# A change to a kernel

A Trainium2 kernel in Tile for eight cores. Each change is traced through the code before it is run; then its result is given, and at the end why.

## The inputs

From the reference program:

~~~python
kernel_name = 'mk_flamingo_gated_d1_seqx_r4_3a1bd9'
~~~

The reference program's inputs, by name, type and shape, before any split over the cores:

~~~text
x: bfloat16 [16, 256, 256]
ctx_1024: bfloat16 [16, 77, 256]
g_xattn: bfloat16 [1]
g_ffn: bfloat16 [1]
L0_xattn_gamma_media: bfloat16 [256]
L0_xattn_beta_media: bfloat16 [256]
L0_xattn_gamma_lat: bfloat16 [256]
L0_xattn_beta_lat: bfloat16 [256]
L0_xattn_Wq: bfloat16 [256, 1024]
L0_xattn_bq: bfloat16 [1024]
L0_xattn_Wkv: bfloat16 [256, 2048]
L0_xattn_bkv: bfloat16 [2048]
L0_xattn_Wo: bfloat16 [1024, 256]
L0_xattn_bo: bfloat16 [256]
L0_ffn_router_weight: bfloat16 [8, 256]
L0_ffn_correction_bias: bfloat16 [8]
L0_ffn_w_gate: bfloat16 [8, 256, 128]
L0_ffn_w_up: bfloat16 [8, 256, 128]
L0_ffn_w_down: bfloat16 [8, 128, 256]
L0_ffn_sw_gate: bfloat16 [256, 128]
L0_ffn_sw_up: bfloat16 [256, 128]
L0_ffn_sw_down: bfloat16 [128, 256]
~~~

## The kernel

This version passes the check below.

~~~python
import concourse.bass as bass
from concourse import mybir
from concourse.masks import make_identity
from concourse.libnrt import PhysicalAddress, get_dma_mask_from_physical, logical_to_physical_core_id
BF = mybir.dt.bfloat16
F32 = mybir.dt.float32
U32 = mybir.dt.uint32
ALU = mybir.AluOpType
ACTF = mybir.ActivationFunctionType
AX = mybir.AxisListType
ENG = mybir.EngineType
EPS = 1e-5
SCALE = 128.0 ** -0.5
NL = 77
NK = 333
KW = (128, 128, 77)
def input_shard_spec():
    return {
        "x": (("core_a", "core_b", "hbm"), None, None),
        "ctx_1024": (("core_a", "core_b", "hbm"), None, None),
    }
def kernel(tc, ins, outs):
    nc = tc.nc
    out = outs[0]
    p = "L0_xattn_"
    f = "L0_ffn_"
    with tc.sbuf_pool(name="const", bufs=1) as cp, tc.sbuf_pool(name="work", bufs=2) as wp, \
            tc.psum_pool(name="pA", bufs=2) as pA, tc.psum_pool(name="pP", bufs=3) as pP, \
            tc.psum_pool(name="pO", bufs=1) as pO, \
            tc.manual_schedule(engines={ENG.PE, ENG.Activation, ENG.DVE, ENG.SP}):
        xt = [cp.tile([128, 2, 256], BF, name=f"xt{b}") for b in range(2)]
        ct = cp.tile([NL, 2, 256], BF, name="ct")
        xv = ins["x"].rearrange("b (t p) d -> b p t d", p=128)
        RA = cp.tile([8, 128], BF, name="RA")
        RB = cp.tile([24, 128], BF, name="RB")
        wq = [cp.tile([128, 2, 512], BF, name=f"wq{i}") for i in range(2)]
        wk = [cp.tile([128, 2, 512], BF, name=f"wk{i}") for i in range(2)]
        wv = cp.tile([128, 2, 1024], BF, name="wv")
        wo = cp.tile([128, 8, 256], BF, name="wo")
        bo = cp.tile([128, 256], BF, name="bo")
        g2 = cp.tile([128, 2], BF, name="g2")
        rw = cp.tile([8, 256], BF, name="rw")
        cb = cp.tile([128, 8], BF, name="cb")
        wg = cp.tile([128, 8, 2, 128], BF, name="wg")
        wu = cp.tile([128, 8, 2, 128], BF, name="wu")
        wd = cp.tile([128, 8, 256], BF, name="wd")
        wgs = cp.tile([128, 1, 2, 128], BF, name="wgs")
        wus = cp.tile([128, 1, 2, 128], BF, name="wus")
        wds = cp.tile([128, 1, 256], BF, name="wds")
        wqv = ins[p + "Wq"].rearrange("(c p) n -> p c n", p=128)
        wkvv = ins[p + "Wkv"].rearrange("(c p) n -> p c n", p=128)
        def rows(n):
            return ins[p + n].rearrange("(r c) -> r c", c=128)
        S = nc.sync.dma_start
        A = nc.scalar.dma_start
        S(out=xt[0][:], in_=xv[0])
        A(out=ct[:], in_=ins["ctx_1024"].rearrange("b p d -> p b d"))
        S(out=RA[4:6, :], in_=rows("gamma_lat"))
        A(out=RA[6:8, :], in_=rows("beta_lat"))
        S(out=RA[0:2, :], in_=rows("gamma_media"))
        A(out=RA[2:4, :], in_=rows("beta_media"))
        S(out=xt[1][:], in_=xv[1])
        S(out=wk[0][:], in_=wkvv[:, :, 0:512])
        A(out=RB[0:8, :], in_=rows("bq"))
        S(out=wq[0][:], in_=wqv[:, :, 0:512])
        A(out=RB[8:24, :], in_=rows("bkv"))
        S(out=wv[:], in_=wkvv[:, :, 1024:2048])
        S(out=wk[1][:], in_=wkvv[:, :, 512:1024])
        S(out=wq[1][:], in_=wqv[:, :, 512:1024])
        late = {
            0: [(wo[:], ins[p + "Wo"].rearrange("(h p) d -> p h d", p=128))],
            1: [(g2[:, 0:1], ins["g_xattn"][:].partition_broadcast(128)),
                (g2[:, 1:2], ins["g_ffn"][:].partition_broadcast(128)),
                (bo[:], ins[p + "bo"][:].partition_broadcast(128)),
                (rw[:], ins[f + "router_weight"][:]),
                (cb[:], ins[f + "correction_bias"][:].partition_broadcast(128))],
            3: [(wg[:], ins[f + "w_gate"].rearrange("e (p c) i -> p e c i", c=2))],
            5: [(wu[:], ins[f + "w_up"].rearrange("e (p c) i -> p e c i", c=2))],
            7: [(wd[:], ins[f + "w_down"].rearrange("e i d -> i e d"))],
            8: [(wgs[:, 0], ins[f + "sw_gate"].rearrange("(p c) i -> p c i", c=2)),
                (wus[:, 0], ins[f + "sw_up"].rearrange("(p c) i -> p c i", c=2)),
                (wds[:, 0], ins[f + "sw_down"][:])],
        }
        ident = cp.tile([128, 128], BF, name="ident")
        mh = cp.tile([128, 4], F32, name="mh")
        nc.gpsimd.memset(mh[:], -0.5)
        make_identity(nc, ident[:])
        io8 = cp.tile([128, 8], F32, name="io8")
        nc.gpsimd.iota(io8[:], pattern=[[1, 8]], base=0, channel_multiplier=0,
                       allow_small_or_imprecise_dtypes=True)
        zz = cp.tile([128, 512], BF, name="zz")
        nc.vector.memset(zz[:], 0.0)
        pw = pA.tile([128, 2, 512], F32, name="pw", tag="A")
        for i in range(10):
            nc.tensor.matmul(pw[:, i % 2], lhsT=zz[:, 0:128], rhs=zz[:], start=True, stop=True)
        warm = cp.tile([128, 4], F32, name="warm")
        nc.scalar.activation(warm[:], zz[:, 0:4], ACTF.Sqrt)
        kvT = [[cp.tile([128, NK], BF, name=f"kvT{b}_{c}") for c in range(2)] for b in range(2)]
        cvA = cp.tile([128, 8], F32, name="cvA")
        cvB = cp.tile([128, 24], F32, name="cvB")
        bqs = cp.tile([128, 8], F32, name="bqs")
        bvb = cp.tile([128, 8], BF, name="bvb")
        def stats(srcs, ns):
            k = len(srcs)
            st = wp.tile([128, k, 6], F32, name="st", tag=f"st{k}")
            mv = wp.tile([128, k, 2], F32, name="mv", tag=f"mv{k}")
            for i, (s_, n) in enumerate(zip(srcs, ns)):
                nc.vector.bn_stats(st[:n, i], s_)
                nc.vector.bn_aggr(mv[:n, i], st[:n, i])
            return mv
        lnst = {}
        def ln_stats(b, fast=False):
            mv = stats([xt[b][:, 0], xt[b][:, 1]], [128, 128])
            mvc = stats([ct[:, b]], [NL])
            rs = wp.tile([128, 3], F32, name="rs", tag="rs")
            nc.vector.tensor_scalar(rs[:, 0:2], mv[:, :, 1], 1.0 + EPS, EPS * EPS, op0=ALU.mult, op1=ALU.add)
            nc.vector.tensor_scalar(rs[:, 2:3], mh[:, 2:3], 0.0, 1.0, op0=ALU.mult, op1=ALU.add)
            nc.vector.tensor_scalar(rs[:NL, 2:3], mvc[:NL, 0, 1:2], EPS, None, op0=ALU.add)
            if fast:
                nc.scalar.activation(rs[:], rs[:], ACTF.Sqrt)
                nc.scalar.activation(warm[:], mh[:], ACTF.Exp)
                nc.vector.reciprocal(rs[:], rs[:])
            else:
                nc.gpsimd.tensor_tensor(rs[:], rs[:], mh[:, 0:3], op=ALU.pow)
            lnst[b] = (mv, mvc, rs)
        def ln_norm(b):
            mv, mvc, rs = lnst[b]
            xls = []
            for i in range(2):
                xl = wp.tile([128, 256], BF, name="xl", tag="xl")
                nc.vector.tensor_scalar(xl[:], xt[b][:, i], mv[:, i, 0:1], rs[:, i:i + 1],
                                        op0=ALU.subtract, op1=ALU.mult)
                xls.append(xl)
            cl = wp.tile([NL, 256], BF, name="cl", tag="cl")
            nc.vector.tensor_scalar(cl[:], ct[:, b], mvc[:NL, 0, 0:1], rs[:NL, 2:3],
                                    op0=ALU.subtract, op1=ALU.mult)
            lnst["x", b] = (xls, cl)
        def ln_tr(b):
            xls, cl = lnst["x", b]
            pts = [pP.tile([128, NK], BF, name=f"ptx{c}", tag="P") for c in range(2)]
            for i in range(2):
                for c in range(2):
                    nc.tensor.transpose(pts[c][:, i * 128:(i + 1) * 128], xls[i][:, c * 128:(c + 1) * 128], ident[:])
            for c in range(2):
                nc.tensor.transpose(pts[c][:, 256:NK], cl[:, c * 128:(c + 1) * 128], ident[0:NL, 0:NL])
            for o, n_, lo in ((0, 256, 4), (256, NL, 0)):
                nc.scalar.activation(kvT[b][0][:, o:o + n_], pts[0][:, o:o + n_], ACTF.Identity,
                                     bias=cvA[:, lo + 2:lo + 3], scale=cvA[:, lo:lo + 1])
                nc.vector.tensor_scalar(kvT[b][1][:, o:o + n_], pts[1][:, o:o + n_], cvA[:, lo + 1:lo + 2],
                                        cvA[:, lo + 3:lo + 4], op0=ALU.mult, op1=ALU.add)
        ln_stats(0, True)
        pr = pP.tile([128, 8], BF, name="pr", tag="P")
        nc.tensor.transpose(pr[:], RA[:], ident[0:8, 0:8])
        nc.vector.tensor_copy(cvA[:], pr[:])
        ln_norm(0)
        ln_tr(0)
        pr = pP.tile([128, 24], BF, name="prb", tag="P")
        nc.tensor.transpose(pr[:], RB[:], ident[0:24, 0:24])
        nc.vector.tensor_copy(cvB[:], pr[:])
        nc.vector.tensor_scalar(bqs[:], cvB[:, 0:8], SCALE, None, op0=ALU.mult)
        qT = [cp.tile([128, 256], BF, name=f"qT{i}") for i in range(16)]
        kT = [cp.tile([128, NK], BF, name=f"kT{i}") for i in range(16)]
        v = [[cp.tile([128, 1024], BF, name=f"v{b}_{k}") for k in range(3)] for b in range(2)]
        def proj_k(i):
            b, h = divmod(i, 8)
            w, o = wk[h // 4], (h % 4) * 128
            ps = pP.tile([128, NK], F32, name="psk", tag="P")
            for c in range(2):
                nc.tensor.matmul(ps[:], lhsT=w[:, c, o:o + 128], rhs=kvT[b][c][:], start=(c == 0), stop=(c == 1))
            nc.vector.tensor_copy(kT[i][:], ps[:])
        def proj_q(i):
            b, h = divmod(i, 8)
            w, o = wq[h // 4], (h % 4) * 128
            ps = pP.tile([128, 256], F32, name="psq", tag="P")
            for c in range(2):
                nc.tensor.matmul(ps[:], lhsT=w[:, c, o:o + 128], rhs=kvT[b][c][:, 0:256],
                                 start=(c == 0), stop=(c == 1))
            nc.scalar.activation(qT[i][:], ps[:], ACTF.Identity, bias=bqs[:, h:h + 1], scale=SCALE)
        def proj_v(b, k, n, dve):
            n_ = KW[k]
            ps = pP.tile([128, 512], F32, name="psv", tag="P")
            for c in range(2):
                nc.tensor.matmul(ps[:n_], lhsT=kvT[b][c][:, k * 128:k * 128 + n_],
                                 rhs=wv[:, c, n * 512:(n + 1) * 512], start=(c == 0), stop=(c == 1))
            (nc.vector.tensor_copy if dve else nc.scalar.copy)(v[b][k][:n_, n * 512:(n + 1) * 512], ps[:n_])
        oT = [cp.tile([128, 256], BF, name=f"oT{i}") for i in range(16)]
        P4 = [cp.tile([128, 2, 384], BF, name=f"P{i}") for i in range(4)]
        aT4 = [cp.tile([128, 6, 128], BF, name=f"aT{i}") for i in range(4)]
        for t_ in P4:
            nc.gpsimd.memset(t_[:, :, NK:384], 0.0)
        sims, nms = {}, {}
        def sim(i):
            ps = pA.tile([128, 2, 512], F32, name="pss", tag="A")
            for qt in range(2):
                nc.tensor.matmul(ps[:, qt, 0:NK], lhsT=qT[i][:, qt * 128:(qt + 1) * 128], rhs=kT[i][:],
                                 start=True, stop=True)
            nm = wp.tile([128, 2], F32, name="nm", tag="nm", bufs=4)
            nc.vector.tensor_reduce(nm[:], ps[:, :, 0:NK], axis=AX.X, op=ALU.max, negate=True)
            sims[i], nms[i] = ps, nm
        sums = {}
        def expo(i):
            ps, nm, P = sims[i], nms[i], P4[i % 4]
            sm = wp.tile([128, 2], F32, name="sm", tag="sm", bufs=4)
            for qt in range(2):
                nc.scalar.activation(P[:, qt, 0:NK], ps[:, qt, 0:NK], ACTF.Exp, bias=nm[:, qt:qt + 1],
                                     accum_out=sm[:, qt:qt + 1])
            sums[i] = sm
        def trans(i):
            P, sm = P4[i % 4], sums[i]
            rc = wp.tile([128, 2], F32, name="rc", tag="rc", bufs=4)
            nc.vector.reciprocal(rc[:], sm[:])
            for qt in range(2):
                nc.vector.tensor_scalar(P[:, qt, 0:NK], P[:, qt, 0:NK], rc[:, qt:qt + 1], None, op0=ALU.mult)
            if i == 15:
                return
            nc.sync.dma_start_transpose(out=aT4[i % 4][:], in_=P[:].rearrange("p a k -> p (a k)"))
        def trans_pe(i):
            P = P4[i % 4]
            pt = pP.tile([128, 6, 128], BF, name="ptp", tag="P")
            for qt in range(2):
                for k in range(3):
                    nc.tensor.transpose(pt[:, qt * 3 + k], P[:, qt, k * 128:(k + 1) * 128], ident[:])
            nc.vector.tensor_copy(aT4[i % 4][:], pt[:])
        def av(i):
            b, h = divmod(i, 8)
            aT = aT4[i % 4][:].rearrange("p (a k) q -> p k a q", a=2)
            po = pO.tile([128, 256], F32, name="po", tag="O")
            for k in range(3):
                n_ = KW[k]
                nc.tensor.matmul(po[:].rearrange("p (a q) -> p a q", a=2), lhsT=v[b][k][:n_, h * 128:(h + 1) * 128],
                                 rhs=aT[:n_, k], start=(k == 0), stop=(k == 2))
            nc.scalar.copy(oT[i][:], po[:])
        tg = cp.tile([128, 2], F32, name="tg")
        rwT = cp.tile([128, 2, 8], BF, name="rwT")
        cbf = cp.tile([128, 8], F32, name="cbf")
        bot = cp.tile([128, 256], F32, name="bot")
        xb = [cp.tile([128, 2, 256], F32, name=f"xb{b}") for b in range(2)]
        x2 = [cp.tile([128, 2, 256], F32, name=f"x2{b}") for b in range(2)]
        ob = [cp.tile([128, 512], BF, name=f"ob{b}") for b in range(2)]
        every = [cp.tile([128, 8, n_], BF, name=f"every{g}") for g, n_ in enumerate((512, 256, 256))]
        M = {}
        def prep():
            nc.scalar.activation(tg[:], g2[:], ACTF.Tanh)
            nc.gpsimd.tensor_copy(cbf[:], cb[:])
            nc.gpsimd.tensor_copy(bvb[:], cvB[:, 16:24])
            pr2 = pP.tile([128, 2, 8], BF, name="pr2", tag="P")
            rwv = rw[:].rearrange("e (p c) -> e c p", c=2)
            for c in range(2):
                nc.tensor.transpose(pr2[:, c, :], rwv[:, c, :], ident[0:8, 0:8])
            nc.vector.tensor_copy(rwT[:], pr2[:])
        def fold_bias():
            pbv = pP.tile([128, 256], F32, name="pbv", tag="P")
            for h in range(8):
                nc.tensor.matmul(pbv[:], lhsT=bvb[:, h:h + 1].to_broadcast([128, 128]), rhs=wo[:, h, :],
                                 start=(h == 0), stop=(h == 7))
            nc.vector.tensor_tensor(bot[:], pbv[:], bo[:], op=ALU.add)
            nc.gpsimd.tensor_scalar(bot[:], bot[:], tg[:, 0:1], None, op0=ALU.mult)
            for b in range(2):
                for t in range(2):
                    nc.gpsimd.tensor_tensor(xb[b][:, t], xt[b][:, t], bot[:], op=ALU.add)
        def mid_wo(b, t, hs=range(8)):
            if 0 in hs:
                M["wo", b, t] = pP.tile([128, 256], F32, name="pwo", tag="P")
            po = M["wo", b, t]
            for h in hs:
                nc.tensor.matmul(po[:], lhsT=oT[b * 8 + h][:, t * 128:(t + 1) * 128], rhs=wo[:, h, :],
                                 start=(h == 0), stop=(h == 7))
            if 7 in hs:
                nc.vector.scalar_tensor_tensor(x2[b][:, t], po[:], tg[:, 0:1], xb[b][:, t],
                                               op0=ALU.mult, op1=ALU.add)
        def mid_stats(b):
            mv = stats([x2[b][:, 0], x2[b][:, 1]], [128, 128])
            rs = wp.tile([128, 3], F32, name="rs2", tag="rs")
            nc.vector.tensor_scalar(rs[:, 0:2], mv[:, :, 1], EPS, None, op0=ALU.add)
            nc.gpsimd.tensor_tensor(rs[:, 0:2], rs[:, 0:2], mh[:, 0:2], op=ALU.pow)
            M["s", b] = (mv, rs)
        def mid_norm(b):
            mv, rs = M["s", b]
            xls = []
            for i in range(2):
                xl = wp.tile([128, 256], BF, name="xl2", tag="xl")
                nc.vector.tensor_scalar(xl[:], x2[b][:, i], mv[:, i, 0:1], rs[:, i:i + 1],
                                        op0=ALU.subtract, op1=ALU.mult)
                xls.append(xl)
            M["xl", b] = xls
        def mid_tr(b):
            pt = pP.tile([128, 2, 256], BF, name="pt2", tag="P")
            for i in range(2):
                xlv = M["xl", b][i][:].rearrange("t (p c) -> t c p", c=2)
                for c in range(2):
                    nc.tensor.transpose(pt[:, c, i * 128:(i + 1) * 128], xlv[:, c, :], ident[:])
            xnT = wp.tile([128, 2, 256], BF, name="xnT", tag="xnT")
            nc.vector.tensor_copy(xnT[:], pt[:])
            M["xnT", b] = xnT
        def mid_logits(b):
            xnT = M["xnT", b]
            pl = pP.tile([128, 2, 8], F32, name="pl", tag="P")
            for t in range(2):
                for c in range(2):
                    nc.tensor.matmul(pl[:, t, :], lhsT=xnT[:, c, t * 128:(t + 1) * 128], rhs=rwT[:, c, :],
                                     start=(c == 0), stop=(c == 1))
            sg = wp.tile([128, 2, 8], F32, name="sg", tag="sg")
            nc.scalar.activation(sg[:], pl[:], ACTF.Tanh, scale=0.5)
            g = nc.vector
            g.tensor_scalar(sg[:], sg[:], 0.5, 0.5, op0=ALU.mult, op1=ALU.add)
            sc = wp.tile([128, 2, 8], F32, name="sc", tag="sc")
            g.tensor_tensor(sc[:], sg[:], cbf[:].unsqueeze(1).to_broadcast([128, 2, 8]), op=ALU.add)
            s4 = sc[:].rearrange("p t (g a c) -> p (t g) a c", g=2, a=2)
            mx = wp.tile([128, 4, 2], F32, name="mx", tag="mx")
            mn = wp.tile([128, 4, 2], F32, name="mn", tag="mn")
            g.tensor_tensor(mx[:], s4[:, :, :, 0], s4[:, :, :, 1], op=ALU.max)
            g.tensor_tensor(mn[:], s4[:, :, :, 0], s4[:, :, :, 1], op=ALU.min)
            t1 = wp.tile([128, 4], F32, name="t1", tag="t1")
            t2 = wp.tile([128, 4], F32, name="t2", tag="t2")
            t3 = wp.tile([128, 4], F32, name="t3", tag="t3")
            g.tensor_tensor(t1[:], mx[:, :, 0], mx[:, :, 1], op=ALU.max)
            g.tensor_tensor(t2[:], mx[:, :, 0], mx[:, :, 1], op=ALU.min)
            g.tensor_tensor(t3[:], mn[:, :, 0], mn[:, :, 1], op=ALU.max)
            g.tensor_tensor(t2[:], t2[:], t3[:], op=ALU.max)
            g.tensor_tensor(t1[:], t1[:], t2[:], op=ALU.add)
            gs = t1[:].rearrange("p (t g) -> p t g", g=2)
            gm = wp.tile([128, 2, 2], F32, name="gm", tag="gm")
            g.tensor_tensor(gm[:, :, 0], gs[:, :, 0], gs[:, :, 1], op=ALU.is_ge)
            g.tensor_tensor(gm[:, :, 1], gs[:, :, 0], gs[:, :, 1], op=ALU.is_lt)
            mk = wp.tile([128, 2, 8], F32, name="mk", tag="mk")
            g.tensor_tensor(mk[:].rearrange("p t (g e) -> p t g e", g=2),
                            sc[:].rearrange("p t (g e) -> p t g e", g=2),
                            gm[:].unsqueeze(3).to_broadcast([128, 2, 2, 4]), op=ALU.mult)
            M["mk", b] = (mk, sg)
        def mid_topk(b):
            mk, sg = M["mk", b]
            m8 = wp.tile([128, 2, 8], F32, name="m8", tag="m8")
            i8 = wp.tile([128, 2, 8], U32, name="i8", tag="i8")
            for t in range(2):
                nc.vector.max(m8[:, t], mk[:, t])
            for t in range(2):
                nc.vector.max_index(i8[:, t], m8[:, t], mk[:, t])
            oh = wp.tile([128, 2, 8], F32, name="oh", tag="oh")
            oh2 = wp.tile([128, 2, 8], F32, name="oh2", tag="oh2")
            iob = io8[:].unsqueeze(1).to_broadcast([128, 2, 8])
            nc.vector.tensor_tensor(oh[:], iob, i8[:, :, 0:1].to_broadcast([128, 2, 8]), op=ALU.is_equal)
            nc.vector.tensor_tensor(oh2[:], iob, i8[:, :, 1:2].to_broadcast([128, 2, 8]), op=ALU.is_equal)
            nc.vector.tensor_tensor(oh[:], oh[:], oh2[:], op=ALU.add)
            nc.vector.tensor_tensor(oh[:], oh[:], sg[:], op=ALU.mult)
            ws = wp.tile([128, 2], F32, name="ws", tag="ws")
            nc.vector.tensor_reduce(ws[:], oh[:], axis=AX.X, op=ALU.add)
            nc.vector.tensor_scalar(ws[:], ws[:], 1e-20, None, op0=ALU.add)
            nc.vector.reciprocal(ws[:], ws[:])
            cm = wp.tile([128, 2, 8], BF, name="cm", tag="cm")
            nc.vector.tensor_tensor(cm[:], oh[:], ws[:].unsqueeze(2).to_broadcast([128, 2, 8]), op=ALU.mult)
            M["cm", b] = cm
        def mid_comb(b):
            cm = M["cm", b]
            cB = wp.tile([128, 8, 256], BF, name="cB", tag="cB")
            for e0 in range(0, 8, 2):
                pc = pP.tile([128, 2, 256], F32, name="pc", tag="P")
                for j in range(2):
                    for t in range(2):
                        nc.tensor.matmul(pc[:, j, t * 128:(t + 1) * 128],
                                         lhsT=cm[:, t, e0 + j:e0 + j + 1].to_broadcast([128, 128]),
                                         rhs=ident[:], start=True, stop=True)
                nc.scalar.copy(cB[:, e0:e0 + 2], pc[:])
            M["cB", b] = cB
        def up(b, e0):
            xnT = M["xnT", b]
            sh = e0 == 8
            ne = 1 if sh else 2
            pg = pA.tile([128, 2, 2, 256], F32, name="pg", tag="A")
            for k, w in enumerate((wgs, wus) if sh else (wg, wu)):
                for j in range(ne):
                    for c in range(2):
                        nc.tensor.matmul(pg[:, k, j], lhsT=w[:, j if sh else e0 + j, c, :], rhs=xnT[:, c, :],
                                         start=(c == 0), stop=(c == 1))
            s = wp.tile([128, 2, 256], BF, name="s", tag="s")
            nc.scalar.activation(s[:, 0:ne], pg[:, 0, 0:ne], ACTF.Silu)
            su = wp.tile([128, 2, 256], BF, name="su", tag="su", bufs=6)
            nc.vector.tensor_tensor(su[:, 0:ne], s[:, 0:ne], pg[:, 1, 0:ne], op=ALU.mult)
            M["su", b, e0] = su
        def comb(b, e0):
            if e0 == 8:
                M["hs", b, 8] = M["su", b, 8]
                return
            hs = wp.tile([128, 2, 256], BF, name="hs", tag="hs", bufs=5)
            nc.vector.tensor_tensor(hs[:], M["su", b, e0][:], M["cB", b][:, e0:e0 + 2], op=ALU.mult)
            M["hs", b, e0] = hs
        def down(b, e0, ts=(0, 1)):
            if ("py", b) not in M:
                M["py", b] = [(pO, pP)[t].tile([128, 256], F32, name=f"py{t}", tag="OP"[t]) for t in range(2)]
            hs = M["hs", b, e0]
            ne = 1 if e0 == 8 else 2
            for t in ts:
                for j in range(ne):
                    nc.tensor.matmul(M["py", b][t][:], lhsT=hs[:, j, t * 128:(t + 1) * 128],
                                     rhs=wds[:, 0, :] if e0 == 8 else wd[:, e0 + j, :],
                                     start=(e0 == 8), stop=(e0 == 6 and j == 1))
        def final(b, t):
            nc.vector.scalar_tensor_tensor(ob[b][:, t * 256:(t + 1) * 256], M["py", b][t][:], tg[:, 1:2],
                                           x2[b][:, t], op0=ALU.mult, op1=ALU.add)
        ov = out.rearrange("(r b) (t p) d -> b p r t d", r=8, p=128)
        pieces = [(0, 0, 2), (1, 0, 1), (1, 1, 1)]
        def gather(g, cc):
            b, t0, nt = pieces[g]
            ev = every[g]
            recv = cc.sems[g]
            mine = ob[b][:, t0 * 256:(t0 + nt) * 256]
            for arm in tc.SwitchCoreId([ENG.Pool, ENG.SP], n=256):
                rank = arm.logical % 8
                first = arm.logical - rank
                def phys(r):
                    return logical_to_physical_core_id((first + r) % 128, arm.node_id_4, trn_type="TRN2")
                if rank:
                    dst = PhysicalAddress.from_phys(phys(0))
                    cc.remote_dma(ev[:, rank], mine, remote_sem=recv, pid=dst.pnc, routing_id=dst.rid,
                                  dma_engine_mask=get_dma_mask_from_physical(phys(rank), phys(0)))
                else:
                    if g == 0:
                        cc.wait_entry_barrier(synchronizes=[ev[:]])
                    n = sum(get_dma_mask_from_physical(phys(r), phys(0)).bit_count() for r in range(1, 8))
                    nc.sync.dma_start(out=ov[b, :, 0, t0:t0 + nt], in_=mine.rearrange("p (t d) -> p t d", t=nt))
                    cc.wait_inc(recv, n, acquire=[ev[:]])
                    for t in range(nt):
                        nc.sync.dma_start(out=ov[b, :, 1:8, t0 + t], in_=ev[:, 1:8, t * 256:(t + 1) * 256])
        proj_k(0)
        proj_q(0)
        proj_k(1)
        proj_q(1)
        sim(0)
        proj_k(2)
        proj_q(2)
        sim(1)
        extra = {
            0: [lambda: ln_stats(1)],
            1: [lambda: ln_norm(1)],
            2: [lambda: ln_tr(1)],
            4: [prep],
            6: [fold_bias],
            10: [lambda: mid_wo(0, 0)],
            11: [lambda: mid_wo(0, 1), lambda: mid_stats(0)],
            12: [lambda: mid_norm(0)],
            13: [lambda: mid_tr(0)],
            14: [lambda: mid_logits(0)],
            15: [lambda: mid_topk(0)],
        }
        for i in range(16):
            expo(i)
            if i + 3 < 16:
                proj_k(i + 3)
                proj_q(i + 3)
            if i < 12:
                m, k = divmod(i, 3)
                proj_v(m // 2, k, m % 2, i % 2 == 1)
            if i >= 2:
                av(i - 2)
            trans(i)
            if i + 2 < 16:
                sim(i + 2)
            for o_, i_ in late.get(i, ()):
                S(out=o_, in_=i_)
            for fn in extra.get(i, ()):
                fn()
        with tc.collective(replica_groups=[list(range(8))], shared_outs=[e[:] for e in every], sems=3) as cc:
            nc.scalar.activation(warm[:], mh[:], ACTF.Silu)
            up(0, 8)
            mid_wo(1, 0, range(6))
            mid_wo(1, 1, range(6))
            trans_pe(15)
            av(14)
            up(0, 0)
            mid_wo(1, 0, [6])
            mid_wo(1, 1, [6])
            av(15)
            mid_comb(0)
            mid_wo(1, 0, [7])
            mid_wo(1, 1, [7])
            mid_stats(1)
            up(0, 2)
            comb(0, 8)
            comb(0, 0)
            down(0, 8)
            down(0, 0)
            mid_norm(1)
            comb(0, 2)
            up(0, 4)
            mid_tr(1)
            down(0, 2)
            mid_logits(1)
            comb(0, 4)
            up(0, 6)
            down(0, 4)
            mid_topk(1)
            comb(0, 6)
            up(1, 8)
            down(0, 6)
            up(1, 0)
            mid_comb(1)
            final(0, 0)
            final(0, 1)
            gather(0, cc)
            comb(1, 8)
            comb(1, 0)
            up(1, 2)
            down(1, 8)
            comb(1, 2)
            up(1, 4)
            down(1, 0)
            comb(1, 4)
            up(1, 6)
            down(1, 2)
            down(1, 4)
            comb(1, 6)
            down(1, 6, (0,))
            final(1, 0)
            gather(1, cc)
            down(1, 6, (1,))
            final(1, 1)
            gather(2, cc)
~~~

## The check

Each version is built for the chip and then run in the instruction-level simulator with its race detector on. The run must end, and the outputs must be finite and agree with the reference within bounds. A version can fail by a data race, a semaphore race, a deadlock, NaN or inf, wrong values, a read of memory that it has not written, or a refusal by the build. The simulator fills memory that was never written with NaN and refuses most reads of bytes that still belong to an earlier tile. Tile gives a tile its slot at its first write; tiles of one tag take their slots in the order in which the code first writes them, while other ready work may be reordered; a deadlock over slots is found when the kernel is built. The race detector takes semaphore waits and drains, with what follows from them, as order. Queue order serves between TensorE's matmuls and transposes, except in the row-tile case below; on another engine it does not order a compute instruction's write after an earlier compute instruction's read, whatever the distance. It also counts as data races, when nothing orders them, two engines on one PSUM bank and 32-partition quadrant, reads included; two matmuls from different row tiles of one tiling mode into one bank and quadrant; and two Pool instructions in which different Q7 cores both read or both write the same 16 partitions, the cores being counted from each operand's start partition. A wait on an engine's compute instruction covers its earlier compute instructions. Most reads of SBUF or PSUM bytes last written under another tensor's name are refused, padding included.

## Change 1, to the kernel above

~~~diff
--- before.py
+++ after.py
@@ -123,16 +123,16 @@
             else:
                 nc.gpsimd.tensor_tensor(rs[:], rs[:], mh[:, 0:3], op=ALU.pow)
             lnst[b] = (mv, mvc, rs)
-        def ln_norm(b):
+        def ln_norm(b, eng):
             mv, mvc, rs = lnst[b]
             xls = []
             for i in range(2):
                 xl = wp.tile([128, 256], BF, name="xl", tag="xl")
-                nc.vector.tensor_scalar(xl[:], xt[b][:, i], mv[:, i, 0:1], rs[:, i:i + 1],
-                                        op0=ALU.subtract, op1=ALU.mult)
+                eng.tensor_scalar(xl[:], xt[b][:, i], mv[:, i, 0:1], rs[:, i:i + 1],
+                                  op0=ALU.subtract, op1=ALU.mult)
                 xls.append(xl)
             cl = wp.tile([NL, 256], BF, name="cl", tag="cl")
-            nc.vector.tensor_scalar(cl[:], ct[:, b], mvc[:NL, 0, 0:1], rs[:NL, 2:3],
+            eng.tensor_scalar(cl[:], ct[:, b], mvc[:NL, 0, 0:1], rs[:NL, 2:3],
                                     op0=ALU.subtract, op1=ALU.mult)
             lnst["x", b] = (xls, cl)
         def ln_tr(b):
@@ -152,7 +152,7 @@
         pr = pP.tile([128, 8], BF, name="pr", tag="P")
         nc.tensor.transpose(pr[:], RA[:], ident[0:8, 0:8])
         nc.vector.tensor_copy(cvA[:], pr[:])
-        ln_norm(0)
+        ln_norm(0, nc.vector)
         ln_tr(0)
         pr = pP.tile([128, 24], BF, name="prb", tag="P")
         nc.tensor.transpose(pr[:], RB[:], ident[0:24, 0:24])
@@ -183,12 +183,19 @@
                 nc.tensor.matmul(ps[:n_], lhsT=kvT[b][c][:, k * 128:k * 128 + n_],
                                  rhs=wv[:, c, n * 512:(n + 1) * 512], start=(c == 0), stop=(c == 1))
             (nc.vector.tensor_copy if dve else nc.scalar.copy)(v[b][k][:n_, n * 512:(n + 1) * 512], ps[:n_])
-        oT = [cp.tile([128, 256], BF, name=f"oT{i}") for i in range(16)]
+        dq = []
+        def dstep(n=1):
+            for _ in range(min(n, len(dq))):
+                dq.pop(0)()
+        GR = ((0, 4), (4, 4), (8, 4), (12, 2), (14, 2))
+        gof = {g0 + j: (g, j) for g, (g0, n_) in enumerate(GR) for j in range(n_)}
+        oG = [cp.tile([128, 2, n_ * 128], BF, name=f"oG{g}") for g, (_, n_) in enumerate(GR)]
+        oT = [cp.tile([128, 2 * n_, 128], BF, name=f"oT{g}") for g, (_, n_) in enumerate(GR)]
         P4 = [cp.tile([128, 2, 384], BF, name=f"P{i}") for i in range(4)]
         aT4 = [cp.tile([128, 6, 128], BF, name=f"aT{i}") for i in range(4)]
         for t_ in P4:
             nc.gpsimd.memset(t_[:, :, NK:384], 0.0)
-        sims, nms = {}, {}
+        sims, nms, sums = {}, {}, {}
         def sim(i):
             ps = pA.tile([128, 2, 512], F32, name="pss", tag="A")
             for qt in range(2):
@@ -196,24 +203,17 @@
                                  start=True, stop=True)
             nm = wp.tile([128, 2], F32, name="nm", tag="nm", bufs=4)
             nc.vector.tensor_reduce(nm[:], ps[:, :, 0:NK], axis=AX.X, op=ALU.max, negate=True)
+            dstep()
             sims[i], nms[i] = ps, nm
-        sums = {}
         def expo(i):
             ps, nm, P = sims[i], nms[i], P4[i % 4]
-            sm = wp.tile([128, 2], F32, name="sm", tag="sm", bufs=4)
+            sm = wp.tile([128, 2], F32, name="sm", tag="sm", bufs=6)
             for qt in range(2):
                 nc.scalar.activation(P[:, qt, 0:NK], ps[:, qt, 0:NK], ACTF.Exp, bias=nm[:, qt:qt + 1],
                                      accum_out=sm[:, qt:qt + 1])
             sums[i] = sm
-        def trans(i):
-            P, sm = P4[i % 4], sums[i]
-            rc = wp.tile([128, 2], F32, name="rc", tag="rc", bufs=4)
-            nc.vector.reciprocal(rc[:], sm[:])
-            for qt in range(2):
-                nc.vector.tensor_scalar(P[:, qt, 0:NK], P[:, qt, 0:NK], rc[:, qt:qt + 1], None, op0=ALU.mult)
-            if i == 15:
-                return
-            nc.sync.dma_start_transpose(out=aT4[i % 4][:], in_=P[:].rearrange("p a k -> p (a k)"))
+            if i < 15:
+                nc.sync.dma_start_transpose(out=aT4[i % 4][:], in_=P[:].rearrange("p a k -> p (a k)"))
         def trans_pe(i):
             P = P4[i % 4]
             pt = pP.tile([128, 6, 128], BF, name="ptp", tag="P")
@@ -223,16 +223,29 @@
             nc.vector.tensor_copy(aT4[i % 4][:], pt[:])
         def av(i):
             b, h = divmod(i, 8)
-            aT = aT4[i % 4][:].rearrange("p (a k) q -> p k a q", a=2)
-            po = pO.tile([128, 256], F32, name="po", tag="O")
-            for k in range(3):
-                n_ = KW[k]
-                nc.tensor.matmul(po[:].rearrange("p (a q) -> p a q", a=2), lhsT=v[b][k][:n_, h * 128:(h + 1) * 128],
-                                 rhs=aT[:n_, k], start=(k == 0), stop=(k == 2))
-            nc.scalar.copy(oT[i][:], po[:])
+            g, j = gof[i]
+            aT = aT4[i % 4]
+            rc = wp.tile([128, 2], F32, name="rc", tag="rc", bufs=4)
+            nc.vector.reciprocal(rc[:], sums[i][:])
+            po = pO.tile([128, 2, 128], F32, name="po", tag="O")
+            for qt in range(2):
+                for k in range(3):
+                    n_ = KW[k]
+                    nc.tensor.matmul(po[:, qt], lhsT=aT[:n_, qt * 3 + k, :], rhs=v[b][k][:n_, h * 128:(h + 1) * 128],
+                                     start=(k == 0), stop=(k == 2))
+            nc.vector.tensor_tensor(oG[g][:, :, j * 128:(j + 1) * 128], po[:],
+                                    rc[:].unsqueeze(2).to_broadcast([128, 2, 128]), op=ALU.mult)
+            dstep()
+            if j == GR[g][1] - 1 and g < 4:
+                nc.sync.dma_start_transpose(out=oT[g][:], in_=oG[g][:].rearrange("p a k -> p (a k)"))
+        def o_tr():
+            pt = pP.tile([128, 4, 128], BF, name="pto", tag="P")
+            for a_ in range(4):
+                nc.tensor.transpose(pt[:, a_], oG[4][:, a_ // 2, (a_ % 2) * 128:(a_ % 2 + 1) * 128], ident[:])
+            nc.vector.tensor_copy(oT[4][:], pt[:])
         tg = cp.tile([128, 2], F32, name="tg")
         rwT = cp.tile([128, 2, 8], BF, name="rwT")
-        cbf = cp.tile([128, 8], F32, name="cbf")
+        cb5 = cp.tile([128, 8], F32, name="cb5")
         bot = cp.tile([128, 256], F32, name="bot")
         xb = [cp.tile([128, 2, 256], F32, name=f"xb{b}") for b in range(2)]
         x2 = [cp.tile([128, 2, 256], F32, name=f"x2{b}") for b in range(2)]
@@ -241,7 +254,7 @@
         M = {}
         def prep():
             nc.scalar.activation(tg[:], g2[:], ACTF.Tanh)
-            nc.gpsimd.tensor_copy(cbf[:], cb[:])
+            nc.gpsimd.tensor_scalar(cb5[:], cb[:], 0.5, None, op0=ALU.add)
             nc.gpsimd.tensor_copy(bvb[:], cvB[:, 16:24])
             pr2 = pP.tile([128, 2, 8], BF, name="pr2", tag="P")
             rwv = rw[:].rearrange("e (p c) -> e c p", c=2)
@@ -263,24 +276,33 @@
                 M["wo", b, t] = pP.tile([128, 256], F32, name="pwo", tag="P")
             po = M["wo", b, t]
             for h in hs:
-                nc.tensor.matmul(po[:], lhsT=oT[b * 8 + h][:, t * 128:(t + 1) * 128], rhs=wo[:, h, :],
+                nc.tensor.matmul(po[:], lhsT=oT[gof[b * 8 + h][0]][:, t * GR[gof[b * 8 + h][0]][1] + gof[b * 8 + h][1], :],
+                                 rhs=wo[:, h, :],
                                  start=(h == 0), stop=(h == 7))
             if 7 in hs:
                 nc.vector.scalar_tensor_tensor(x2[b][:, t], po[:], tg[:, 0:1], xb[b][:, t],
                                                op0=ALU.mult, op1=ALU.add)
         def mid_stats(b):
-            mv = stats([x2[b][:, 0], x2[b][:, 1]], [128, 128])
-            rs = wp.tile([128, 3], F32, name="rs2", tag="rs")
-            nc.vector.tensor_scalar(rs[:, 0:2], mv[:, :, 1], EPS, None, op0=ALU.add)
-            nc.gpsimd.tensor_tensor(rs[:, 0:2], rs[:, 0:2], mh[:, 0:2], op=ALU.pow)
+            st = wp.tile([128, 2, 6], F32, name="st2", tag="st2")
+            mv = wp.tile([128, 2, 2], F32, name="mv2", tag="mv2")
+            rs = wp.tile([128, 2], F32, name="rs2", tag="rs2")
             M["s", b] = (mv, rs)
-        def mid_norm(b):
+            def one(t):
+                nc.vector.bn_stats(st[:, t], x2[b][:, t])
+            def agg():
+                for t in range(2):
+                    nc.vector.bn_aggr(mv[:, t], st[:, t])
+            def fin():
+                nc.vector.tensor_scalar(rs[:], mv[:, :, 1], EPS, None, op0=ALU.add)
+                nc.gpsimd.tensor_tensor(rs[:], rs[:], mh[:, 0:2], op=ALU.pow)
+            dq.extend([lambda: one(0), lambda: one(1), agg, fin])
+        def mid_norm(b, eng):
             mv, rs = M["s", b]
             xls = []
             for i in range(2):
                 xl = wp.tile([128, 256], BF, name="xl2", tag="xl")
-                nc.vector.tensor_scalar(xl[:], x2[b][:, i], mv[:, i, 0:1], rs[:, i:i + 1],
-                                        op0=ALU.subtract, op1=ALU.mult)
+                eng.tensor_scalar(xl[:], x2[b][:, i], mv[:, i, 0:1], rs[:, i:i + 1],
+                                  op0=ALU.subtract, op1=ALU.mult)
                 xls.append(xl)
             M["xl", b] = xls
         def mid_tr(b):
@@ -299,68 +321,78 @@
                 for c in range(2):
                     nc.tensor.matmul(pl[:, t, :], lhsT=xnT[:, c, t * 128:(t + 1) * 128], rhs=rwT[:, c, :],
                                      start=(c == 0), stop=(c == 1))
-            sg = wp.tile([128, 2, 8], F32, name="sg", tag="sg")
-            nc.scalar.activation(sg[:], pl[:], ACTF.Tanh, scale=0.5)
-            g = nc.vector
-            g.tensor_scalar(sg[:], sg[:], 0.5, 0.5, op0=ALU.mult, op1=ALU.add)
-            sc = wp.tile([128, 2, 8], F32, name="sc", tag="sc")
-            g.tensor_tensor(sc[:], sg[:], cbf[:].unsqueeze(1).to_broadcast([128, 2, 8]), op=ALU.add)
-            s4 = sc[:].rearrange("p t (g a c) -> p (t g) a c", g=2, a=2)
-            mx = wp.tile([128, 4, 2], F32, name="mx", tag="mx")
-            mn = wp.tile([128, 4, 2], F32, name="mn", tag="mn")
-            g.tensor_tensor(mx[:], s4[:, :, :, 0], s4[:, :, :, 1], op=ALU.max)
-            g.tensor_tensor(mn[:], s4[:, :, :, 0], s4[:, :, :, 1], op=ALU.min)
-            t1 = wp.tile([128, 4], F32, name="t1", tag="t1")
-            t2 = wp.tile([128, 4], F32, name="t2", tag="t2")
-            t3 = wp.tile([128, 4], F32, name="t3", tag="t3")
-            g.tensor_tensor(t1[:], mx[:, :, 0], mx[:, :, 1], op=ALU.max)
-            g.tensor_tensor(t2[:], mx[:, :, 0], mx[:, :, 1], op=ALU.min)
-            g.tensor_tensor(t3[:], mn[:, :, 0], mn[:, :, 1], op=ALU.max)
-            g.tensor_tensor(t2[:], t2[:], t3[:], op=ALU.max)
-            g.tensor_tensor(t1[:], t1[:], t2[:], op=ALU.add)
-            gs = t1[:].rearrange("p (t g) -> p t g", g=2)
-            gm = wp.tile([128, 2, 2], F32, name="gm", tag="gm")
-            g.tensor_tensor(gm[:, :, 0], gs[:, :, 0], gs[:, :, 1], op=ALU.is_ge)
-            g.tensor_tensor(gm[:, :, 1], gs[:, :, 0], gs[:, :, 1], op=ALU.is_lt)
-            mk = wp.tile([128, 2, 8], F32, name="mk", tag="mk")
-            g.tensor_tensor(mk[:].rearrange("p t (g e) -> p t g e", g=2),
-                            sc[:].rearrange("p t (g e) -> p t g e", g=2),
-                            gm[:].unsqueeze(3).to_broadcast([128, 2, 2, 4]), op=ALU.mult)
-            M["mk", b] = (mk, sg)
-        def mid_topk(b):
-            mk, sg = M["mk", b]
-            m8 = wp.tile([128, 2, 8], F32, name="m8", tag="m8")
-            i8 = wp.tile([128, 2, 8], U32, name="i8", tag="i8")
-            for t in range(2):
-                nc.vector.max(m8[:, t], mk[:, t])
-            for t in range(2):
-                nc.vector.max_index(i8[:, t], m8[:, t], mk[:, t])
-            oh = wp.tile([128, 2, 8], F32, name="oh", tag="oh")
-            oh2 = wp.tile([128, 2, 8], F32, name="oh2", tag="oh2")
-            iob = io8[:].unsqueeze(1).to_broadcast([128, 2, 8])
-            nc.vector.tensor_tensor(oh[:], iob, i8[:, :, 0:1].to_broadcast([128, 2, 8]), op=ALU.is_equal)
-            nc.vector.tensor_tensor(oh2[:], iob, i8[:, :, 1:2].to_broadcast([128, 2, 8]), op=ALU.is_equal)
-            nc.vector.tensor_tensor(oh[:], oh[:], oh2[:], op=ALU.add)
-            nc.vector.tensor_tensor(oh[:], oh[:], sg[:], op=ALU.mult)
-            ws = wp.tile([128, 2], F32, name="ws", tag="ws")
-            nc.vector.tensor_reduce(ws[:], oh[:], axis=AX.X, op=ALU.add)
-            nc.vector.tensor_scalar(ws[:], ws[:], 1e-20, None, op0=ALU.add)
-            nc.vector.reciprocal(ws[:], ws[:])
-            cm = wp.tile([128, 2, 8], BF, name="cm", tag="cm")
-            nc.vector.tensor_tensor(cm[:], oh[:], ws[:].unsqueeze(2).to_broadcast([128, 2, 8]), op=ALU.mult)
-            M["cm", b] = cm
-        def mid_comb(b):
-            cm = M["cm", b]
-            cB = wp.tile([128, 8, 256], BF, name="cB", tag="cB")
-            for e0 in range(0, 8, 2):
-                pc = pP.tile([128, 2, 256], F32, name="pc", tag="P")
-                for j in range(2):
-                    for t in range(2):
-                        nc.tensor.matmul(pc[:, j, t * 128:(t + 1) * 128],
-                                         lhsT=cm[:, t, e0 + j:e0 + j + 1].to_broadcast([128, 128]),
-                                         rhs=ident[:], start=True, stop=True)
-                nc.scalar.copy(cB[:, e0:e0 + 2], pc[:])
-            M["cB", b] = cB
+            T = {}
+            def tl(n, shape, dt=F32):
+                T[n] = wp.tile(shape, dt, name=n, tag=n)
+                return T[n]
+            V = nc.vector
+            th = tl("th", [128, 2, 8])
+            nc.scalar.activation(th[:], pl[:], ACTF.Tanh, scale=0.5)
+            def s1():
+                V.scalar_tensor_tensor(tl("sc", [128, 2, 8])[:], th[:], 0.5,
+                                       cb5[:].unsqueeze(1).to_broadcast([128, 2, 8]), op0=ALU.mult, op1=ALU.add)
+                V.tensor_scalar(tl("sg", [128, 2, 8])[:], th[:], 0.5, 0.5, op0=ALU.mult, op1=ALU.add)
+            def s2():
+                s4 = T["sc"][:].rearrange("p t (g a c) -> p (t g) a c", g=2, a=2)
+                V.tensor_tensor(tl("mx", [128, 4, 2])[:], s4[:, :, :, 0], s4[:, :, :, 1], op=ALU.max)
+                V.tensor_tensor(tl("mn", [128, 4, 2])[:], s4[:, :, :, 0], s4[:, :, :, 1], op=ALU.min)
+            def s3():
+                mx, mn = T["mx"], T["mn"]
+                V.tensor_tensor(tl("t2", [128, 4])[:], mx[:, :, 0], mx[:, :, 1], op=ALU.min)
+                V.tensor_tensor(tl("t3", [128, 4])[:], mn[:, :, 0], mn[:, :, 1], op=ALU.max)
+                V.tensor_tensor(tl("t1", [128, 4])[:], mx[:, :, 0], mx[:, :, 1], op=ALU.max)
+            def s4_():
+                V.tensor_tensor(T["t2"][:], T["t2"][:], T["t3"][:], op=ALU.max)
+            def s5():
+                V.tensor_tensor(T["t1"][:], T["t1"][:], T["t2"][:], op=ALU.add)
+            def s6():
+                gs = T["t1"][:].rearrange("p (t g) -> p t g", g=2)
+                gm = tl("gm", [128, 2, 2])
+                V.tensor_tensor(gm[:, :, 0], gs[:, :, 0], gs[:, :, 1], op=ALU.is_ge)
+                V.tensor_tensor(gm[:, :, 1], gs[:, :, 0], gs[:, :, 1], op=ALU.is_lt)
+            def s7():
+                V.tensor_tensor(tl("mk", [128, 2, 8])[:].rearrange("p t (g e) -> p t g e", g=2),
+                                T["sc"][:].rearrange("p t (g e) -> p t g e", g=2),
+                                T["gm"][:].unsqueeze(3).to_broadcast([128, 2, 2, 4]), op=ALU.mult)
+            def s8():
+                m8 = tl("m8", [128, 2, 8])
+                for t in range(2):
+                    V.max(m8[:, t], T["mk"][:, t])
+            def s9():
+                i8 = tl("i8", [128, 2, 8], U32)
+                for t in range(2):
+                    V.max_index(i8[:, t], T["m8"][:, t], T["mk"][:, t])
+            def s10():
+                iob = io8[:].unsqueeze(1).to_broadcast([128, 2, 8])
+                V.tensor_tensor(tl("oh", [128, 2, 8])[:], iob, T["i8"][:, :, 0:1].to_broadcast([128, 2, 8]),
+                                op=ALU.is_equal)
+                V.tensor_tensor(tl("oh2", [128, 2, 8])[:], iob, T["i8"][:, :, 1:2].to_broadcast([128, 2, 8]),
+                                op=ALU.is_equal)
+            def s11():
+                V.tensor_tensor(T["oh"][:], T["oh"][:], T["oh2"][:], op=ALU.add)
+            def s12():
+                V.tensor_tensor(T["oh"][:], T["oh"][:], T["sg"][:], op=ALU.mult)
+            def s13():
+                V.tensor_reduce(tl("ws", [128, 2])[:], T["oh"][:], axis=AX.X, op=ALU.add)
+            def s14():
+                V.tensor_scalar(T["ws"][:], T["ws"][:], 1e-20, None, op0=ALU.add)
+            def s15():
+                V.reciprocal(T["ws"][:], T["ws"][:])
+            def s16():
+                V.tensor_tensor(tl("cm", [128, 2, 8], BF)[:], T["oh"][:],
+                                T["ws"][:].unsqueeze(2).to_broadcast([128, 2, 8]), op=ALU.mult)
+                M["cm", b] = T["cm"]
+            M["cB", b] = wp.tile([128, 8, 256], BF, name="cB", tag="cB")
+            dq.extend([s1, s2, s3, s4_, s5, s6, s7, s8, s9, s10, s11, s12, s13, s14, s15, s16])
+        def cbc(b, e0):
+            cm, cB = M["cm", b], M["cB", b]
+            pc = pP.tile([128, 2, 256], F32, name="pc", tag="P")
+            for j in range(2):
+                for t in range(2):
+                    nc.tensor.matmul(pc[:, j, t * 128:(t + 1) * 128],
+                                     lhsT=cm[:, t, e0 + j:e0 + j + 1].to_broadcast([128, 128]),
+                                     rhs=ident[:], start=True, stop=True)
+            nc.scalar.copy(cB[:, e0:e0 + 2], pc[:])
         def up(b, e0):
             xnT = M["xnT", b]
             sh = e0 == 8
@@ -373,8 +405,9 @@
                                          start=(c == 0), stop=(c == 1))
             s = wp.tile([128, 2, 256], BF, name="s", tag="s")
             nc.scalar.activation(s[:, 0:ne], pg[:, 0, 0:ne], ACTF.Silu)
-            su = wp.tile([128, 2, 256], BF, name="su", tag="su", bufs=6)
+            su = wp.tile([128, 2, 256], BF, name="su", tag="su", bufs=8)
             nc.vector.tensor_tensor(su[:, 0:ne], s[:, 0:ne], pg[:, 1, 0:ne], op=ALU.mult)
+            dstep()
             M["su", b, e0] = su
         def comb(b, e0):
             if e0 == 8:
@@ -382,6 +415,7 @@
                 return
             hs = wp.tile([128, 2, 256], BF, name="hs", tag="hs", bufs=5)
             nc.vector.tensor_tensor(hs[:], M["su", b, e0][:], M["cB", b][:, e0:e0 + 2], op=ALU.mult)
+            dstep()
             M["hs", b, e0] = hs
         def down(b, e0, ts=(0, 1)):
             if ("py", b) not in M:
@@ -424,34 +458,35 @@
         proj_q(0)
         proj_k(1)
         proj_q(1)
+        ln_stats(1)
         sim(0)
+        ln_norm(1, nc.gpsimd)
+        proj_v(0, 0, 0, False)
         proj_k(2)
         proj_q(2)
         sim(1)
+        vq = [(m // 2, k, m % 2) for m in range(4) for k in range(3)][1:]
         extra = {
-            0: [lambda: ln_stats(1)],
-            1: [lambda: ln_norm(1)],
+            0: [lambda: proj_v(*vq.pop(0), False)],
             2: [lambda: ln_tr(1)],
             4: [prep],
             6: [fold_bias],
-            10: [lambda: mid_wo(0, 0)],
-            11: [lambda: mid_wo(0, 1), lambda: mid_stats(0)],
-            12: [lambda: mid_norm(0)],
-            13: [lambda: mid_tr(0)],
-            14: [lambda: mid_logits(0)],
-            15: [lambda: mid_topk(0)],
+            11: [lambda: mid_wo(0, 0)],
+            12: [lambda: mid_wo(0, 1), lambda: mid_stats(0)],
+            13: [lambda: dstep(1), lambda: mid_norm(0, nc.gpsimd)],
+            14: [lambda: mid_tr(0)],
+            15: [lambda: mid_logits(0)],
         }
         for i in range(16):
             expo(i)
             if i + 3 < 16:
                 proj_k(i + 3)
                 proj_q(i + 3)
-            if i < 12:
-                m, k = divmod(i, 3)
-                proj_v(m // 2, k, m % 2, i % 2 == 1)
+                dstep()
             if i >= 2:
                 av(i - 2)
-            trans(i)
+            if vq:
+                proj_v(*vq.pop(0), i % 3 == 2)
             if i + 2 < 16:
                 sim(i + 2)
             for o_, i_ in late.get(i, ()):
@@ -460,51 +495,64 @@
                 fn()
         with tc.collective(replica_groups=[list(range(8))], shared_outs=[e[:] for e in every], sems=3) as cc:
             nc.scalar.activation(warm[:], mh[:], ACTF.Silu)
+            trans_pe(15)
             up(0, 8)
-            mid_wo(1, 0, range(6))
-            mid_wo(1, 1, range(6))
-            trans_pe(15)
             av(14)
+            mid_wo(1, 0, range(4))
+            mid_wo(1, 1, range(4))
+            av(15)
             up(0, 0)
-            mid_wo(1, 0, [6])
-            mid_wo(1, 1, [6])
-            av(15)
-            mid_comb(0)
-            mid_wo(1, 0, [7])
-            mid_wo(1, 1, [7])
+            mid_wo(1, 0, (4, 5))
+            mid_wo(1, 1, (4, 5))
+            o_tr()
+            up(0, 2)
+            mid_wo(1, 0, (6, 7))
+            mid_wo(1, 1, (6, 7))
+            dstep(99)
             mid_stats(1)
-            up(0, 2)
+            dstep(99)
+            up(0, 4)
+            cbc(0, 0)
+            cbc(0, 2)
+            mid_norm(1, nc.vector)
             comb(0, 8)
             comb(0, 0)
             down(0, 8)
             down(0, 0)
-            mid_norm(1)
+            cbc(0, 4)
+            cbc(0, 6)
             comb(0, 2)
-            up(0, 4)
+            up(0, 6)
             mid_tr(1)
             down(0, 2)
             mid_logits(1)
             comb(0, 4)
-            up(0, 6)
+            dstep(1)
+            up(1, 8)
             down(0, 4)
-            mid_topk(1)
+            dstep(2)
             comb(0, 6)
-            up(1, 8)
+            dstep(2)
+            up(1, 0)
+            dstep(2)
             down(0, 6)
-            up(1, 0)
-            mid_comb(1)
             final(0, 0)
+            dstep(2)
             final(0, 1)
+            dstep(2)
             gather(0, cc)
+            up(1, 2)
+            dstep(99)
+            for e in (0, 2, 4, 6):
+                cbc(1, e)
             comb(1, 8)
             comb(1, 0)
-            up(1, 2)
             down(1, 8)
+            up(1, 4)
             comb(1, 2)
-            up(1, 4)
             down(1, 0)
+            up(1, 6)
             comb(1, 4)
-            up(1, 6)
             down(1, 2)
             down(1, 4)
             comb(1, 6)
~~~

### Trace

1. The diff, hunk by hunk.
   - `ln_norm(b, eng)`: the engine becomes a parameter (tags "xl", "cl").
   - `dq`/`dstep`: a list of deferred closures, popped one per `dstep()` call.
   - `GR`, `gof`, `oG`, and `oT` regrouped into five tiles.
   - `sim` gains a `dstep`. `expo` takes over the DMA transpose, now of unnormalised P; `sm` bufs go 4 to 6.
   - `trans` goes; `av` swaps operands, writes `po` as [q, d], scales by `rc` into `oG`, calls `dstep`, and transposes whole groups by DMA. `o_tr` is new.
   - `cbf` becomes `cb5` (bias plus 0.5).
   - `mid_wo` indexes `oT` by group.
   - `mid_stats` only queues four closures; `rs` moves to tag "rs2". `mid_norm` takes an engine.
   - `mid_logits` queues 16 closures and absorbs `mid_topk`; `mid_comb` becomes `cbc(b, e0)`.
   - `up` (su bufs 8) and `comb` gain a `dstep`.
   - The main loop and tail are reordered.

2. `ln_norm(1, nc.gpsimd)`. Its operands are `xt[1]`, `mv`, `rs`, `ct` and the xl/cl tiles, all SBUF, so the Pool engine's lack of PSUM access is not met. `ln_stats(1)` is emitted before it and writes `rs` and `mv`. The two earlier "xl" tiles are last read in `ln_tr(0)`, written earlier, so the two slots come free. Closed.

3. Softmax. Does unnormalised P hurt? Exp with bias −max gives values at most 1, and `rc = 1/sums[i]` is applied per query row after AV. `po` has queries on partitions, so `rc[:].unsqueeze(2)` matches [128, 2, 128]. Columns NK:384 of P4 are memset, so the transpose reads written bytes. `sm` for i is read in `av(i)`, two trips later, within six buffers. For i=15 no DMA transpose is issued; `trans_pe(15)` writes `aT4[3]` after `av(11)` has read it. Closed.

4. `av` matmuls. `lhsT=aT[:n_, qt*3+k, :]` is [n_, 128 queries], and rhs is [n_, 128] of `v`. Two groups share the one bank of `po`. The Trainium skill's PSUM page says a first matmul clears bits of the bank, not data, and breaks only an accumulation group still open; group qt=0 ends before qt=1 starts. Closed.

5. `oG`/`oT`. Group 0 covers i=0..3, DMA-transposed in `av(3)`; group 1 in `av(7)`; group 2 in `av(11)`; group 3 in `av(13)`. `oG[g]` flattens as (qt, j), giving block `t*n + j`, which `mid_wo` indexes as `t * GR[g][1] + j`. For i=15: g=4, j=1, t=1 gives block 3. `o_tr` writes block a_ from `oG[4][:, a_//2, (a_%2)*128...]`, so block 3 is qt 1, j 1. `o_tr` follows `av(15)` and precedes `mid_wo(1, t, (6, 7))`. `mid_wo(0, ·)` runs at trips 11 and 12, after `av(7)` at trip 9. Closed.

6. `cb5`: 0.5·tanh + (bias + 0.5) equals sigmoid + bias, the former `sc`. `prep` at trip 4 writes it, before the first use after trip 15. Closed.

7. `mid_stats(0)` and `mid_norm(0)`. `dq.extend([lambda: one(0), lambda: one(1), agg, fin])` means four pops are needed before `rs` is complete. Only `fin` writes `rs`: `nc.vector.tensor_scalar(rs[:], mv[:, :, 1], EPS, ...)`, then pow on Pool. How many pops occur before `mid_norm(0, nc.gpsimd)`?
   - Trip 12: the `dstep` calls in the projection branch, `av(10)` and `sim(14)` all precede the extras, with `dq` empty. The extras then run `mid_wo(0, 1)` and `mid_stats(0)`: length 4.
   - Trip 13: `expo(13)` has no `dstep`. `i + 3 = 16` fails, so the `dstep` in that branch is skipped. `av(11)` pops `one(0)`. `vq` held 11 entries after the first projection, used up by trip 9: one taken in each of trips 0 to 9, plus one more in the extra of trip 0. `proj_v` has no `dstep` anyway. `sim(15)` runs since 15 < 16 and pops `one(1)`. The extra `lambda: dstep(1)` pops `agg`.
   - Then `mid_norm(0, nc.gpsimd)` is traced with `fin` still in `dq`.

8. Does anything else write that `rs`? The tile is `wp.tile([128, 2], F32, name="rs2", tag="rs2")`, created inside `mid_stats(0)`, and the tag is used nowhere but `mid_stats`. `mid_norm` reads `rs[:, i:i + 1]` as a scalar operand for i=0 and 1. At that point in the code no instruction has written the tile, and it does not yet have a slot, since a slot comes with the first write. `fin` is popped at trip 14 by `av(12)`, after both reads. Dependencies are formed from the order in which instructions are traced, so the later write is at most a write after a read; it cannot supply the value. This is a read of never-written memory, on every schedule.

9. Remaining queue users. `mid_logits(0)` at trip 15 queues 16 closures; `dstep(99)` in the tail empties them before `cbc(0, 0)` needs `M["cm", 0]`. `mid_stats(1)` is followed at once by `dstep(99)`, so `mid_norm(1, nc.vector)` finds `rs` written. For b=1, `dstep(99)` comes before the `cbc(1, e)` loop. Only the b=0 norm is short by a pop.

10. PSUM tag "P" in the tail: the two `pwo` tiles hold two of three slots until heads 6 and 7 finish; `o_tr` takes the third. `cbc` follows both `pwo` reads. `py1` then holds one slot, leaving two for `pc`, `pt2` and `pl`. Tag "su" has eight slots, and `up(0, 8)` to `up(0, 4)` need four before the combs begin. No slot cycle appears.

11. Weighing. The one fault found is certain: three pops against four queued closures, so `mid_norm(0, nc.gpsimd)` reads `rs2` before `fin` writes it. Whether it is met at build or in simulation, it is a read of a tile with no written bytes. NaN downstream would be only its consequence. The forecast is a failure by an unwritten read.

Verdict before the run: it reads memory that it has not written, or goes out of bounds (chance of passing: 3 in 100).

### Result

The version read memory that it had not written, or went out of bounds.

~~~text
concourse.bass_interp.WorkerFailure: Worker process crashed during simulation: 1 (exit code 1), 2 (exit code 1), 3 (exit code 1), 4 (exit code 1), 5 (exit code 1), 6 (exit code 1), 7 (exit code 1), 8 (exit code 1)
Worker 1 raised RuntimeError: Attempt to read data for sbuf tensor rs2_797 (id: 166) accessed memory that's uninitialized
(The other workers' errors are in this exception's `raised`, and on stderr.)
~~~

## Trying a fix

Steps 7 and 8 found this fault. `rs2_797` in the message is the `rs2` tile of `mid_stats(0)`, refused as uninitialized when `mid_norm(0, nc.gpsimd)` reads it on worker 1, with `fin`, the fourth closure, still queued after three pops.

~~~diff
--- before.py
+++ after.py
@@ -474,5 +474,5 @@
             11: [lambda: mid_wo(0, 0)],
             12: [lambda: mid_wo(0, 1), lambda: mid_stats(0)],
-            13: [lambda: dstep(1), lambda: mid_norm(0, nc.gpsimd)],
+            13: [lambda: dstep(2), lambda: mid_norm(0, nc.gpsimd)],
             14: [lambda: mid_tr(0)],
             15: [lambda: mid_logits(0)],
~~~

In trip 13 `av(11)` and `sim(15)` pop the two `one` closures, and `dstep(2)` pops `agg` and `fin`, so `rs2` is written before the norm reads it. The queue then stays empty until `mid_logits(0)` adds 16 closures, which `dstep(99)` drains. No tile or slot is added. The remaining risk is a second fault hidden by the first, such as a shifted routing choice or an order in the tail. Chance of passing: 88 in 100.

The patched version passed the check.

The run confirms that emitting `fin` before the norm, where `agg` already stood, closes the refused read, and that no second fault showed; the patched version was not run on a chip. The patch cures the fault and adds only the order that the data needs. It gives up just the spacing of `agg` and `fin` over two `dstep` calls. `dstep(99)` straight after `mid_stats(0)`, as the tail does for `mid_stats(1)`, is another place to mend, by reading; it was not run.

## Why change 1 failed

The rule comes from the code and the message: a Python closure emits nothing until it is called, so the norm's read of `rs` preceded any write of that tile in program order; its other scalars, in `mv`, had been written by `agg`. Before the change `mid_stats` issued its instructions when called, one trip ahead of the norm, and that protected these lines.

On a chip the norm would multiply by whatever bytes the slot held, so the result would be wrong there too; not run.

The trace in hindsight. The forecast was right, by the right cause. Step 7 decided it by counting pops against closures, and step 8 by finding the sole writer after both reads; both hold. The pass of the patched version, with one changed line, settles for the simulator the doubts that steps 2 to 6, 9 and 10 closed by reading: the Pool norm, the scaling after AV, the grouped transposes and the tag "P" slots.

To carry over. When work is turned into queued closures drained by counted calls, count the pops actually reached between the enqueue and the first consumer, including branches skipped in the last trips, and check that the closure writing the consumed tile is among them.
